# A change to a kernel

A Trainium2 kernel in raw Bass. Each change is traced through the code before it is run; then its result is given, and at the end why.

## The inputs

The reference program's inputs, by name, type and shape:

~~~text
x: float32 [8, 64, 128, 128]
L0_conv_row_in_w: float32 [256, 64]
L0_conv_row_conv_w: float32 [128, 1, 4]
L0_conv_row_conv_b: float32 [128]
L0_conv_row_xp_w: float32 [36, 128]
L0_conv_row_dt_w: float32 [128, 4]
L0_conv_row_dt_b: float32 [128]
L0_conv_row_A_log: float32 [128, 16]
L0_conv_row_D: float32 [128]
L0_conv_row_out_w: float32 [64, 128]
L0_conv_col_in_w: float32 [256, 64]
L0_conv_col_conv_w: float32 [128, 1, 4]
L0_conv_col_conv_b: float32 [128]
L0_conv_col_xp_w: float32 [36, 128]
L0_conv_col_dt_w: float32 [128, 4]
L0_conv_col_dt_b: float32 [128]
L0_conv_col_A_log: float32 [128, 16]
L0_conv_col_D: float32 [128]
L0_conv_col_out_w: float32 [64, 128]
L0_conv_gn_w: float32 [64]
L0_conv_gn_b: float32 [64]
L1_conv_conv_w: float32 [64, 64]
L1_conv_conv_b: float32 [64]
~~~

## The kernel

This version passes the check below. Parts that the changes do not touch are left out, as marked.

~~~python
from contextlib import ExitStack
import concourse.bass as bass
from concourse import mybir
ALU = mybir.AluOpType
ACT = mybir.ActivationFunctionType
F32 = mybir.dt.float32
BF16 = mybir.dt.bfloat16
P = 128
TAPS = 4
# ... lines 10 to 17 stand in the diff
def unit_parts(unit):
    return (unit // 2) % 2, unit // 4, (2 * (unit % 2), 2 * (unit % 2) + 1)
def build(nc, x, inT, convT, xpT, xpdt, dtT, alog, chan, outT, gn, mixT, eye, sel, statesum, groupmean, out):
    B, C, H, W = x.shape
    DI = 2 * C
    L = W
    TOK = SEQS * L
    TILES = H // SEQS
# ... lines 26 to 31 stand in the diff
    GW = W + 2
    GR = HALF + 2
    HS_AT = GR * GW
    assert H == W == P and DI == P and HS_AT + GR * W <= XP
    with ExitStack() as ctx:
        def sb(name, shape, dt=F32):
            return ctx.enter_context(nc.sbuf_tensor(name, shape, dt))
        def sem(name):
# ... lines 40 to 46 stand in the diff
        Bb = sb("Bb", [P, 2, 2, TOK])
        Cb = sb("Cb", [P, 2, 2, TOK])
        tmp0 = sb("tmp0", [P, 2, TOK])
# ... lines 50 to 59 stand in the diff
        B_w = sb("B_w", [P, 2, P])
        C_w = sb("C_w", [P, 2, P])
        D_w = sb("D_w", [P, 2, P])
        out_w = sb("out_w", [P, 2, C])
        A_s = sb("A_s", [P, 2, STATES])
        chan_s = sb("chan_s", [P, 2, 3])
        gn_s = sb("gn_s", [P, 3])
        sel_s = sb("sel_s", [3 * 32, 4, P], BF16)
        sum_s = sb("sum_s", [P, 4, 32])
        mean_s = sb("mean_s", [P, P])
        mix_s = sb("mix_s", [P, P])
        stats = sb("stats", [P, PIX // 512, 6])
        st = sb("st", [P, 16])
        pd = ctx.enter_context(nc.psum_tensor("pd", [P, 2, 2, 512], F32))
        pu = ctx.enter_context(nc.psum_tensor("pu", [P, 2, 512], F32))
        py = ctx.enter_context(nc.psum_tensor("py", [P, 512], F32))
        pre = ctx.enter_context(nc.psum_tensor("pre", [P, 512], F32))
# ... lines 77 to 82 left out
        delta_ready = sem("delta_ready")
        du_ready = sem("du_ready")
        hc_used = sem("hc_used")
        conv_ready = sem("conv_ready")
        z_ready = sem("z_ready")
# ... lines 88 to 94 stand in the diff
        z_step = sem("z_step")
        dpre_read = sem("dpre_read")
        sp_step = sem("sp_step")
        split_step = sem("split_step")
        bc_read = sem("bc_read")
        mulb_done = sem("mulb_done")
        scan_done = sem("scan_done")
        conv_read = sem("conv_read")
        z_read = sem("z_read")
        u_ready = sem("u_ready")
        zs_ready = sem("zs_ready")
        gate_done = sem("gate_done")
# ... lines 107 to 109 left out
        du_made = sem("du_made")
        drest_done = sem("drest_done")
        dparts_ready = sem("dparts_ready")
        xrec_done = sem("xrec_done")
        mulc_done = sem("mulc_done")
# ... lines 115 to 131 left out
        stored = sem("stored")
        ST = 1088
        def scratch(o, at, n):
# ... lines 135 to 141 stand in the diff
        eye_t = xrec[:, 2 * ST:2 * ST + P]
        mix_t = xrec[:, 2 * ST + P:2 * ST + 2 * P]
        sel_t = xrec[0:3 * 32, 2 * ST + 2 * P:2 * ST + 6 * P]
        def window(o, i, odd, shift):
            if o == 0:
                at = (i * SEQS + (HALF if odd else 0) + PAD) * S + PAD + shift
                return xp[:, bass.ds(at, SEQS * S)].rearrange("p (s w) -> p s w", w=S)[:, :, 0:L]
            at = i * 2 * SEQS + (SEQS if odd else 0) + PAD + (PAD + shift) * S
            return xp[:, bass.ds(at, L * S)].rearrange("p (t w) -> p w t", w=S)[:, 0:SEQS, :]
        def tokens(ap, backward):
            a = ap.rearrange("p (s t) -> p s t", s=SEQS)
            return a[:, :, L - 1::-1] if backward else a
# ... lines 154 to 161 left out
            return g_all[:, 1 + c * CR:1 + (c + 1) * CR, 1:1 + W]
        def phases(eng, start, body, flush):
            with eng.Fori(0, B) as b:
# ... lines 165 to 175 stand in the diff
        block = ctx.enter_context(nc.Block())
        @block.sync
        def _(sp):
            for o in range(2):
                for h in range(2):
                    sp.dma_start(in_t[o][C * h:C * h + C, :], inT[o]).then_inc(loaded, 16)
                sp.dma_start(cw_t[o], convT[o].partition_broadcast(P)).then_inc(loaded, 16)
                sp.dma_start(xp_t[o], xpT[o]).then_inc(loaded, 16)
# ... lines 184 to 187 left out
                sp.dma_start(out_w[:, o, :], outT[o]).then_inc(loaded, 16)
            for h in range(2):
                sp.dma_start(gn_s[C * h:C * h + C, :], gn).then_inc(loaded, 16)
                sp.dma_start(mix_t[C * h:C * h + C, 0:C], mixT).then_inc(loaded, 16)
            sp.dma_start(eye_t, eye).then_inc(loaded, 16)
            sp.dma_start(sel_t, sel).then_inc(loaded, 16)
            sp.dma_start(sum_s[:].rearrange("p j m -> p (j m)"), statesum).then_inc(loaded, 16)
            sp.dma_start(mean_s[:], groupmean).then_inc(loaded, 16)
            def interior(lo, shift):
                at = PAD * S + PAD - shift
                a = xp[lo:lo + C, at:at + H * S].rearrange("p (r w) -> p r w", w=S)
                return a[:, :, 0:W]
            def load_ring(n, first):
                for j in range(4):
                    if j > (1 if first else 0):
                        sp.wait_ge(du_ready, n * UNITS + 4 * j - 4)
                    for t in range(2):
                        if j == 0:
                            sp.wait_ge((dparts_ready, uparts_ready)[t], n + 1)
# ... lines 207 to 209 left out
            def tiles(n0):
                load_ring(n0, True)
                with sp.Fori(1, TILES) as i:
                    load_ring(n0 + i, False)
            with sp.Fori(0, B) as b:
# ... lines 215 to 219 left out
                sp.dma_start(interior(C, 1), image).then_inc(x_loaded, 16)
                tiles(b * PER_IMAGE)
                sp.wait_ge(z_ready, b * PER_IMAGE + TILES)
                sp.dma_start(interior(C, S), image).then_inc(x_loaded, 16)
                tiles(b * PER_IMAGE + TILES)
                sp.wait_ge(z_ready, b * PER_IMAGE + PER_IMAGE)
                for h in range(2):
                    sp.dma_start(g_all[C * h:C * h + C, 1:1 + HALF, 1:1 + W],
                                 image[:, HALF * h:HALF * h + HALF, :]).then_inc(g_loaded, 16)
                sp.wait_ge(g_done, b * 8 + 8)
                sp.dma_start(g_all[0:C, GR - 1, 1:1 + W], g_all[C:P, 1, 1:1 + W]).then_inc(halo_loaded, 16)
                sp.dma_start(g_all[C:P, 0, 1:1 + W], g_all[0:C, GR - 2, 1:1 + W]).then_inc(halo_loaded, 16)
                result = out[bass.ds(b, 1)].rearrange("a c h w -> (a c) (h w)")
                for c in range(4):
                    sp.wait_ge(final_done, b * 16 + 4 * c + 4)
                    for h in range(2):
                        sp.dma_start(result[:, h * PIX + c * (PIX // 4):h * PIX + (c + 1) * (PIX // 4)],
                                     xrec[C * h:C * h + C, c * (PIX // 4):(c + 1) * (PIX // 4)]
# ... lines 238 to 241 left out
        def _(pe):
            pe.wait_ge(loaded, 16 * N_LOADS)
            for o in range(2):
                if o == 1:
# ... lines 246 to 271 stand in the diff
                if unit % 4 == 0:
                    pe.wait_ge(ring_loaded[tensor][j % 2], n * 96 + 48 * (j // 2) + 48)
                for k, q in enumerate(quads):
# ... lines 275 to 313 stand in the diff
                    mm.then_inc(out_ready, 1)
            def start(b, o, n0):
# ... lines 316 to 375 stand in the diff
                pe.matmul(pre[:, 0:2], mean_s[:], st[:, 0:2], start=True, stop=True).then_inc(gm_ready, 1)
                for c in range(PIX // 512):
                    if c % 4 == 0:
# ... lines 379 to 381 left out
                    for r in range(3):
                        mm = pe.matmul(pd[:, (c // 2) % 2, c % 2, :], mix_s[:],
                                       rows_all[:, SEQS * c + r:SEQS * c + r + SEQS, :],
                                       start=(r == 0), stop=(r == 2))
                    mm.then_inc(mix_ready, 1)
        @block.scalar
        def _(act):
# ... lines 389 to 393 left out
            def exps(o, n, unit, first):
                _, j, quads = unit_parts(unit)
                act.wait_ge(delta_ready, n * UNITS + unit + 1)
                if not (first and unit < 2):
                    act.wait_ge(scan_done, n * UNITS + unit - 1)
                for k, q in enumerate(quads):
                    v = pd[:, unit % 2, k, :].rearrange("p (s t) -> p s t", s=SEQS)
                    ins = act.activation(decay[:, unit % 2, k, :, 1:L], v[:, :, 1:L], ACT.Exp,
                                         scale=A_s[:, o, 4 * j + q:4 * j + q + 1])
                ins.then_inc(exp_done, 1)
            def silu_sigmoid(m, step):
                t0, t1 = tmp0[:].rearrange("p d t -> p (d t)"), tmp1[:].rearrange("p d t -> p (d t)")
                if step == 0:
                    act.wait_ge(conv_read, m * 2 + 2)
                    act.activation(t1, t0, ACT.Exp, scale=-1.0).then_inc(silu_step, 1)
                elif step == 1:
                    act.wait_ge(silu_step, m * 3 + 1)
                    act.activation(t1, t1, ACT.Ln, bias=1.0).then_inc(silu_step, 1)
                else:
                    act.wait_ge(silu_step, m * 3 + 2)
                    act.activation(t1, t1, ACT.Exp, scale=-1.0).then_inc(silu_step, 1)
            def z_sigmoid(m, step):
                zin, zout = tmp2[:, 0, :], tmp2[:, 1, :]
                if step == 0:
                    act.wait_ge(z_read, m + 1)
                    act.activation(zout, zin, ACT.Exp, scale=-1.0).then_inc(z_step, 1)
                elif step == 1:
                    act.wait_ge(z_step, m * 3 + 1)
                    act.activation(zout, zout, ACT.Ln, bias=1.0).then_inc(z_step, 1)
                else:
                    act.wait_ge(z_step, m * 3 + 2)
                    act.activation(zout, zout, ACT.Exp, scale=-1.0).then_inc(z_step, 1)
            def read_dpre(o, m, d):
# ... lines 427 to 433 stand in the diff
                    act.activation(t0, t0, ACT.Exp, scale=-1.0).then_inc(sp_step, 1)
                elif step == 1:
# ... lines 436 to 442 stand in the diff
                if step == 0:
                    for t in range(2):
                        for k in range(2):
                            act.wait_ge(ring_loaded[t][k], m * 96)
                    act.wait_ge(delta_made, m + 1)
                elif step == 1:
                    act.wait_ge(du_made, m + 1)
                else:
                    act.wait_ge((drest_done, urest_done)[tensor], m + 1)
                whole = ((delta, tmp1), (tmp2, tmp0))[part][tensor]
                act.activation(parts[:, part, tensor, :], whole[:].rearrange("p d t -> p (d t)"),
                               ACT.Copy).then_inc(split_step, 1)
            def read_bc(m, par, k):
                act.wait_ge(bc_ready, m * 4 + k + 1)
                act.activation((Bb, Cb)[k // 2][:, par, k % 2, :], pre[:, :], ACT.Copy).then_inc(bc_read, 1)
            def start(b, o, n0):
# ... lines 459 to 503 stand in the diff
                act.wait_ge(rstd_step, b * 2 + 1)
                act.activation(st[:, 7:8], st[:, 6:7], ACT.Exp, scale=-0.5).then_inc(rstd_step, 1)
# ... lines 506 to 518 left out
        def _(dve):
# ... lines 520 to 524 left out
            for o in range(2):
                for m, (lower, upper) in enumerate(((0, 1), (2, 3), (3, 2), (1, 0))):
                    for h, tap in ((0, lower), (1, upper)):
# ... lines 528 to 534 stand in the diff
                dve.tensor_scalar(out_w[:, o, :], out_w[:, o, :], 0.25, None, ALU.mult)
                dve.wait_ge(w_exp, o + 1)
                dve.tensor_scalar(A_s[:, o, :], A_s[:, o, :], -1.0, None, ALU.mult)
                dve.wait_ge(w_pe, o + 1)
                dve.tensor_copy(dt_w[:, o, :], pre[:, 0:P]).then_inc(w_dve, 1)
            dve.tensor_copy(sel_s[:].rearrange("p j m -> p (j m)"), sel_t)
            for h in range(2):
                r = slice(C * h, C * h + C)
                ins = dve.tensor_scalar(mix_s[r, C * h:C * h + C], mix_t[r, 0:C], 1.0 / 9.0, None, ALU.mult)
            ins.then_inc(w_dve, 1)
            dve.wait_ge(w_dve, 3)
            def mulb(n, par, unit, first):
                d = unit_parts(unit)[0]
# ... lines 548 to 561 stand in the diff
                dve.wait_ge(conv_ready, m * 2 + d + 1)
# ... lines 563 to 582 stand in the diff
            def log1p(m):
                dve.wait_ge(corr_done, m + 1)
                dve.tensor_tensor(tmp1[:], tmp1[:], tmp2[:], ALU.subtract).then_inc(log_done, 1)
# ... lines 586 to 594 stand in the diff
                                  ALU.subtract).then_inc(drest_done, 1)
            def delta_last(m):
                dve.wait_ge(split_step, m * 4 + 3)
                dve.tensor_tensor(parts[:, 2, 0, :].rearrange("p (d t) -> p d t", d=2), tmp2[:],
                                  parts[:, 1, 0, :].rearrange("p (d t) -> p d t", d=2),
                                  ALU.subtract).then_inc(dparts_ready, 1)
            def read_out(o, m, i, odd):
                dve.wait_ge(out_ready, m + 1)
                if o == 0:
                    dve.tensor_copy(xrec[C * odd:C * odd + C, bass.ds(i * TOK, TOK)],
                                    pre[C * odd:C * odd + C, :]).then_inc(xrec_done, 1)
                else:
                    at = i * 2 * SEQS + (SEQS if odd else 0)
                    v = xrec[:].rearrange("p (r w) -> p r w", w=W)[:, :, bass.ds(at, SEQS)]
                    dve.tensor_tensor(v, v, pre[:, 0:SEQS * HALF].rearrange("p (s r) -> p r s", s=SEQS),
                                      ALU.add).then_inc(xrec_done, 1)
            def start(b, o, n0):
                if o == 0:
                    dve.wait_ge(final_done, b * 16)
                    for h in range(2):
                        r = slice(C * h, C * h + C)
                        dve.memset(xp[r, 0:PAD * S + PAD - h], 0.0)
                        at = (PAD + 1) * S - h
                        dve.memset(xp[r, at:at + (H - 1) * S].rearrange("p (r w) -> p r w", w=S)[:, :, 0:PAD], 0.0)
                        ins = dve.memset(xp[r, (H + PAD) * S - h:XP], 0.0)
                    ins.then_inc(pads_ready, 1)
                else:
                    dve.wait_ge(z_ready, b * PER_IMAGE + TILES)
                    dve.memset(xp[C:P, (H + PAD - 1) * S:(H + PAD) * S], 0.0).then_inc(pads_ready, 1)
                if o == 0:
                    dve.wait_ge(stored, b * 128)
                else:
# ... lines 627 to 673 stand in the diff
                for c in range(PIX // 512):
                    ins = dve.bn_stats(stats[:, c, :], xrec[:, c * 512:(c + 1) * 512])
# ... lines 676 to 681 left out
                dve.scalar_tensor_tensor(st[:, 1:2], st[:, 2:3], st[:, 2:3], st[:, 3:4], ALU.mult,
                                         ALU.add).then_inc(stat_done, 1)
                dve.wait_ge(gm_ready, b + 1)
                dve.tensor_copy(st[:, 2:4], pre[:, 0:2]).then_inc(stat_done, 1)
                dve.wait_ge(stat_done, b * 10 + 4)
                dve.tensor_tensor(st[:, 4:5], st[:, 2:3], st[:, 2:3], ALU.mult).then_inc(stat_done, 1)
# ... lines 688 to 692 left out
                dve.tensor_tensor(st[:, 8:9], st[:, 7:8], gn_s[:, 0:1], ALU.mult).then_inc(stat_done, 1)
                dve.wait_ge(stat_done, b * 10 + 8)
                dve.tensor_tensor(st[:, 9:10], st[:, 2:3], st[:, 8:9], ALU.mult).then_inc(stat_done, 1)
# ... lines 696 to 707 left out
                dve.tensor_tensor(g_all[0:C, 0, 1:1 + W], g_all[0:C, 1, 1:1 + W], g_all[0:C, 2, 1:1 + W], ALU.add)
                dve.tensor_tensor(g_all[C:P, GR - 1, 1:1 + W], g_all[C:P, GR - 2, 1:1 + W],
                                  g_all[C:P, GR - 3, 1:1 + W], ALU.add).then_inc(edge_done, 1)
                dve.wait_ge(edge_done, e0 + 1)
                dve.tensor_scalar(g_all[0:C, 0, 1:1 + W], g_all[0:C, 0, 1:1 + W], 0.5, None, ALU.mult)
                dve.tensor_scalar(g_all[C:P, GR - 1, 1:1 + W], g_all[C:P, GR - 1, 1:1 + W], 0.5, None,
                                  ALU.mult).then_inc(edge_done, 1)
# ... lines 715 to 720 left out
                dve.tensor_scalar(g_all[:, :, 0], g_all[:, :, 0], 0.5, None, ALU.mult)
                dve.tensor_scalar(g_all[:, :, GW - 1], g_all[:, :, GW - 1], 0.5, None, ALU.mult).then_inc(edge_done, 1)
# ... lines 723 to 730 left out
                for c in range(PIX // 512):
                    dve.wait_ge(mix_ready, b * 16 + c + 1)
                    dve.scalar_tensor_tensor(
                        xrec[:, c * 512:(c + 1) * 512].rearrange("p (r w) -> p r w", w=W),
                        pd[:, (c // 2) % 2, c % 2, :].rearrange("p (r w) -> p r w", w=W), gn_s[:, 2:3],
                        g_all[:, 1 + SEQS * c:1 + SEQS * c + SEQS, 1:1 + W], ALU.add, ALU.add).then_inc(final_done, 1)
        @block.gpsimd
        def _(pool):
            def mulc(n, par, unit, first):
                d = unit_parts(unit)[0]
# ... lines 741 to 750 stand in the diff
                                   ALU.subtract).then_inc(urest_done, 1)
            def du_last(m):
                pool.wait_ge(split_step, m * 4 + 4)
                pool.tensor_tensor(parts[:, 2, 1, :].rearrange("p (d t) -> p d t", d=2), tmp0[:],
# ... lines 755 to 770 stand in the diff
                    pool.tensor_tensor(chunk(xrec, c), chunk(xrec, c), chunk(sig_all, c), ALU.mult).then_inc(act_done, 1)
def kernel(**inputs):
# ... lines 773 to 778 left out
    di = a["L0_conv_row_D"].shape[0]
    c = a["x"].shape[1]
# ... lines 781 to 783 left out
    for q in range(4):
        sel[:, q, :] = (rows % 32)[:, None] == (8 * q + m // STATES)[None, :]
    statesum = np.zeros((P, 4, 32), np.float32)
    for j in range(4):
        statesum[:, j, :] = (8 * j + p // STATES)[:, None] == np.arange(32)[None, :]
# ... lines 789 to 791 left out
    ins = {
# ... lines 793 to 795 left out
        "xpT": both("xp_w", lambda w: w.T),
        "xpdt": both("xp_w", lambda w: w[:w.shape[0] - 2 * STATES]),
        "dtT": both("dt_w", lambda w: w.T),
        "alog": both("A_log", lambda w: w.reshape(-1, P).T),
        "chan": np.stack([both("conv_b", lambda w: w), both("dt_b", lambda w: w), both("D", lambda w: w)], -1),
        "outT": both("out_w", lambda w: w.T[place]),
# ... lines 802 to 810 left out
    for name, v in ins.items():
        v = np.ascontiguousarray(v)
        arrays[f"in_{name}_dram"] = v
        args.append(nc.dram_tensor(f"in_{name}_dram", v.shape, mybir.dt.from_np(v.dtype), kind="ExternalInput").ap())
# ... lines 815 to 818 left out
~~~

## The check

Each version is built for the chip and then run in the instruction-level simulator with its race detector on. The run must end, and the outputs must be finite and agree with the reference within bounds. A version can fail by a data race, a semaphore race, a deadlock, NaN or inf, wrong values, a read of memory that it has not written, or a refusal by the build. The simulator fills memory that was never written with NaN and refuses most reads of bytes that still belong to an earlier tile. The race detector takes semaphore waits and drains, with what follows from them, as order. Queue order serves between TensorE's matmuls and transposes, except in the row-tile case below; on another engine it does not order a compute instruction's write after an earlier compute instruction's read, whatever the distance. It also counts as data races, when nothing orders them, two engines on one PSUM bank and 32-partition quadrant, reads included; two matmuls from different row tiles of one tiling mode into one bank and quadrant; and two Pool instructions in which different Q7 cores both read or both write the same 16 partitions, the cores being counted from each operand's start partition. A wait on an engine's compute instruction covers its earlier compute instructions. Most reads of SBUF or PSUM bytes last written under another tensor's name are refused, padding included.

## Change 1, to the kernel above

~~~diff
--- before.py
+++ after.py
@@ -10,8 +10,7 @@
 STATES = 16
 SEQS = 4
 UNITS = 16
-SUMS = UNITS // 2
-BC_SLOTS = (10, 12, 13, 14)
+LAG = 5
 SILU_FLOOR = -44.0
 GN_GROUPS = 4
 GN_EPS = 1e-5
@@ -26,6 +25,7 @@
     PER_IMAGE = 2 * TILES
     HALF = H // 2
     PIX = HALF * W
+    XPW = xpT.shape[-1]
     S = W + TAPS - 1
     PAD = TAPS - 1
     XP = (H + 2 * PAD) * S + PAD
@@ -40,7 +40,7 @@
             return ctx.enter_context(nc.semaphore(name))
         xp = sb("xp", [P, XP])
         xrec = sb("xrec", [P, PIX])
-        u = sb("u", [P, 2, TOK])
+        u = sb("u", [P, 2, 2, TOK])
         delta = sb("delta", [P, 2, TOK])
         parts = sb("parts", [P, 3, 2, 2 * TOK], BF16)
         ring = sb("ring", [3 * 32, 2, 2, 2 * TOK], BF16)
@@ -50,10 +50,9 @@
         tmp1 = sb("tmp1", [P, 2, TOK])
         tmp2 = sb("tmp2", [P, 2, TOK])
         decay = sb("decay", [P, 2, 2, SEQS, L])
-        hid = sb("hid", [P, 2, 2, TOK])
-        hc = sb("hc", [P, 4, 2, TOK])
-        zs = sb("zs", [P, 2, TOK])
-        yg = sb("yg", [P, TOK])
+        hid = sb("hid", [P, 4, 2, TOK])
+        hc = sb("hc", [P, 2, 2, TOK])
+        zs = sb("zs", [P, TOK])
         conv_w = sb("conv_w", [P, 2, 4, P])
         z_w = sb("z_w", [P, 2, P])
         dt_w = sb("dt_w", [P, 2, P])
@@ -88,7 +87,6 @@
         dpre_ready = sem("dpre_ready")
         bc_ready = sem("bc_ready")
         out_ready = sem("out_ready")
-        skip_done = sem("skip_done")
         ring_loaded = [[sem(f"ring_loaded_{t}_{k}") for k in range(2)] for t in ("delta", "du")]
         exp_done = sem("exp_done")
         silu_step = sem("silu_step")
@@ -135,7 +133,7 @@
             return xrec[:, o * ST + at:o * ST + at + n]
         in_t = [scratch(o, 0, 256) for o in range(2)]
         cw_t = [scratch(o, 256, 512) for o in range(2)]
-        xp_t = [scratch(o, 768, 36) for o in range(2)]
+        xp_t = [scratch(o, 768, XPW) for o in range(2)]
         al_t = [scratch(o, 804, 16) for o in range(2)]
         xd_t = [scratch(o, 820, P) for o in range(2)]
         dt_t = [scratch(o, 948, P) for o in range(2)]
@@ -165,11 +163,13 @@
                 for o in range(2):
                     n0 = b * PER_IMAGE + o * TILES
                     start(b, o, n0)
-                    body(o, 0, n0, 0, True, False)
-                    with eng.Fori(0, TILES // 2 - 1) as k:
-                        body(o, k, n0 + 2 * k + 1, 1, False, False)
-                        body(o, k + 1, n0 + 2 * k + 2, 0, False, False)
-                    body(o, TILES // 2 - 1, n0 + TILES - 1, 1, False, True)
+                    body(o, 0, n0, 0, True, True, True)
+                    with eng.Fori(0, TILES // 2 - 2) as k:
+                        body(o, k, n0 + 2 * k + 1, 1, False, True, True)
+                        body(o, k + 1, n0 + 2 * k + 2, 0, False, True, True)
+                    body(o, TILES // 2 - 2, n0 + TILES - 3, 1, False, True, True)
+                    body(o, TILES // 2 - 1, n0 + TILES - 2, 0, False, False, True)
+                    body(o, TILES // 2 - 1, n0 + TILES - 1, 1, False, False, False)
                     flush(b, o, n0 + TILES - 1)
                     if o == 1:
                         yield b
@@ -246,26 +246,23 @@
                     pe.wait_ge(w_dve, 1)
                 pe.matmul(pre[:, 0:P], xd_t[o][0:4, :], dt_t[o][0:4, :], start=True, stop=True).then_inc(w_pe, 1)
             pe.wait_ge(w_dve, 3)
-            def conv(o, i, odd, m, direction):
+            def conv(o, i, odd, direction):
                 w = conv_w[:, o, 2 * direction:2 * direction + 2, :]
                 first, second = ((-3, -1), (0, 2))[direction]
                 pe.matmul(pre[:, :], w[:, 0, :], window(o, i, odd, first), start=True, stop=False)
                 pe.matmul(pre[:, :], w[:, 1, :], window(o, i, odd, second),
                           start=False, stop=True).then_inc(conv_ready, 1)
-            def fill_z(o, i, odd, m):
-                pe.wait_ge(conv_read, m * 2 + 2)
+            def fill_z(o, i, odd):
                 pe.matmul(pre[:, :], z_w[:, o, :], window(o, i, odd, 0), start=True, stop=True).then_inc(z_ready, 1)
-            def fill_dpre(o, m, direction):
-                if direction:
+            def fill_dpre(o, m, par, direction):
+                if direction == 0:
+                    pe.wait_ge(u_ready, m + 1)
+                else:
                     pe.wait_ge(dpre_read, m * 2 + 1)
-                pe.matmul(pre[:, :], dt_w[:, o, :], u[:, direction, :],
+                pe.matmul(pre[:, :], dt_w[:, o, :], u[:, par, direction, :],
                           start=True, stop=True).then_inc(dpre_ready, 1)
-            def fill_bc(o, m, k):
-                if k == 0:
-                    pe.wait_ge(dpre_read, m * 2 + 2)
-                else:
-                    pe.wait_ge(bc_read, m * 4 + k)
-                pe.matmul(pre[:, :], (B_w, C_w)[k // 2][:, o, :], u[:, k % 2, :],
+            def fill_bc(o, par, k):
+                pe.matmul(pre[:, :], (B_w, C_w)[k // 2][:, o, :], u[:, par, k % 2, :],
                           start=True, stop=True).then_inc(bc_ready, 1)
             def spread_one(n, unit, tensor, banks, ready):
                 d, j, quads = unit_parts(unit)
@@ -275,39 +272,34 @@
                     mm = pe.matmul(banks[:, k, :], sel_s[:, q, :], ring[:, j % 2, tensor, d * TOK:(d + 1) * TOK],
                                    start=True, stop=True)
                 mm.then_inc(ready, 1)
-            def spread(n, unit, with_delta, with_du, first):
-                if with_delta:
-                    if not (first and unit < 2):
-                        pe.wait_ge(exp_done, n * UNITS + unit - 1)
-                    spread_one(n, unit, 0, pd[:, unit % 2], delta_ready)
-                if with_du:
-                    if not (first and unit == 1):
-                        pe.wait_ge(mulb_done, n * UNITS + unit - 1)
-                    if unit == 0:
-                        spread_one(n - 1, UNITS - 1, 1, pu, du_ready)
-                    else:
-                        spread_one(n, unit - 1, 1, pu, du_ready)
-            def state_sum(n, c):
-                d, j = c % 2, c // 2
-                pe.wait_ge(mulc_done, n * UNITS + 2 * c + 2)
-                for q in range(4):
-                    mm = pe.matmul(py[32 * q:32 * q + 32, :], sum_s[:, j, :],
-                                   tokens(hc[:, (2 * c + q // 2) % 4, q % 2, :], d),
-                                   start=False, stop=(c == SUMS - 1), skip_group_check=True)
+            def spread_du(n, unit, first):
+                if not (first and unit == 0):
+                    pe.wait_ge(mulb_done, n * UNITS + unit)
+                spread_one(n, unit, 1, pu, du_ready)
+            def spread_delta(n, unit, first):
+                if not (first and unit < 2):
+                    pe.wait_ge(exp_done, n * UNITS + unit - 1)
+                spread_one(n, unit, 0, pd[:, unit % 2], delta_ready)
+            def state_sum(n, unit):
+                d, j, quads = unit_parts(unit)
+                pe.wait_ge(mulc_done, n * UNITS + unit + 1)
+                for k, q in enumerate(quads):
+                    mm = pe.matmul(py[32 * q:32 * q + 32, :], sum_s[:, j, :], tokens(hc[:, unit % 2, k, :], d),
+                                   start=False, stop=(unit >= UNITS - 2), skip_group_check=True)
                 mm.then_inc(hc_used, 1)
-            def skip_term(o, n, first):
+            def skip_term(o, n, par, first):
                 if not first:
                     pe.wait_ge(gate_done, n)
-                pe.matmul(py[:, :], D_w[:, o, :], u[:, 0, :], start=True, stop=False, skip_group_check=True)
-                pe.matmul(py[:, :], D_w[:, o, :], tokens(u[:, 1, :], 1), start=False, stop=False,
-                          skip_group_check=True).then_inc(skip_done, 1)
+                pe.matmul(py[:, :], D_w[:, o, :], u[:, par, 0, :], start=True, stop=False, skip_group_check=True)
+                pe.matmul(py[:, :], D_w[:, o, :], tokens(u[:, par, 1, :], 1), start=False, stop=False,
+                          skip_group_check=True)
             def fill_out(o, m, odd):
                 pe.wait_ge(gate_done, m + 1)
                 if o == 0:
-                    pe.matmul(pre[C * odd:C * odd + C, :], out_w[:, o, :], yg[:, :],
+                    pe.matmul(pre[C * odd:C * odd + C, :], out_w[:, o, :], zs[:, :],
                               start=True, stop=True).then_inc(out_ready, 1)
                 else:
-                    v = yg[:, :].rearrange("p (s t) -> p s t", s=SEQS)
+                    v = zs[:, :].rearrange("p (s t) -> p s t", s=SEQS)
                     for h in range(2):
                         mm = pe.matmul(pre[C * h:C * h + C, 0:SEQS * HALF], out_w[:, o, :],
                                        v[:, :, HALF * h:HALF * h + HALF], start=True, stop=True)
@@ -316,60 +308,70 @@
                 pe.wait_ge(x_loaded, b * 48 + (32 if o == 0 else 48))
                 pe.wait_ge(pads_ready, b * 2 + o + 1)
                 pe.wait_ge(xrec_done, n0)
-                conv(o, 0, 0, n0, 0)
+                conv(o, 0, 0, 0)
                 pe.wait_ge(conv_read, n0 * 2 + 1)
-                conv(o, 0, 0, n0, 1)
-                fill_z(o, 0, 0, n0)
-                pe.wait_ge(z_read, n0 + 1)
-                pe.wait_ge(u_ready, n0 + 1)
+                conv(o, 0, 0, 1)
+                pe.wait_ge(conv_read, n0 * 2 + 2)
                 for d in range(2):
-                    fill_dpre(o, n0, d)
+                    fill_dpre(o, n0, 0, d)
+                pe.wait_ge(dpre_read, n0 * 2 + 2)
                 for k in range(4):
-                    fill_bc(o, n0, k)
-            def body(o, k, n, par, first, last):
-                m, mpar, mi = n + 1, 1 - par, (k + 1 if par else k)
+                    if k:
+                        pe.wait_ge(bc_read, n0 * 4 + k)
+                    fill_bc(o, 0, k)
+                pe.wait_ge(bc_read, n0 * 4 + 4)
+                for d in range(2):
+                    conv(o, 0, 1, d)
+                    pe.wait_ge(conv_read, n0 * 2 + 3 + d)
+            def body(o, i, n, par, first, stage_a, stage_b):
+                m, mpar = n + 1, 1 - par
                 for s in range(UNITS):
-                    spread(n, s, True, not (first and s == 0), first)
-                    if not first:
-                        if s == 1:
-                            state_sum(n - 1, SUMS - 2)
-                        if s == 3:
-                            state_sum(n - 1, SUMS - 1)
-                        if s == 6:
-                            if last:
-                                pe.wait_ge(bc_read, n * 4 + 4)
-                            else:
-                                pe.wait_ge(z_read, m + 1)
-                            fill_out(o, n - 1, 1 - par)
-                    if not last:
-                        if s == 0:
-                            pe.wait_ge(bc_read, n * 4 + 4)
-                            conv(o, mi, mpar, m, 0)
-                        if s == 2:
-                            pe.wait_ge(conv_read, m * 2 + 1)
-                            conv(o, mi, mpar, m, 1)
-                        if s == 4:
-                            fill_z(o, mi, mpar, m)
-                        if s == 7:
-                            if first:
-                                pe.wait_ge(z_read, m + 1)
-                            else:
-                                pe.wait_ge(xrec_done, n)
-                            pe.wait_ge(u_ready, m + 1)
-                            fill_dpre(o, m, 0)
-                        if s == 8:
-                            fill_dpre(o, m, 1)
-                        if s in BC_SLOTS:
-                            fill_bc(o, m, BC_SLOTS.index(s))
-                    if s == 5:
-                        skip_term(o, n, first)
-                    if s % 2 and s >= 5:
-                        state_sum(n, (s - 5) // 2)
+                    if not (first and s == 0):
+                        spread_du(n if s else n - 1, (s - 1) % UNITS, first)
+                    spread_delta(n, s, first)
+                    if s == LAG:
+                        skip_term(o, n, par, first)
+                    if s >= LAG:
+                        state_sum(n, s - LAG)
+                    elif not first:
+                        state_sum(n - 1, UNITS + s - LAG)
+                    if stage_b and s == 4:
+                        if not first:
+                            pe.wait_ge(conv_read, m * 2 + 2)
+                        fill_dpre(o, m, mpar, 0)
+                    if stage_b and s == 5:
+                        fill_dpre(o, m, mpar, 1)
+                    if not first and s == 7:
+                        if stage_b:
+                            pe.wait_ge(dpre_read, m * 2 + 2)
+                        else:
+                            pe.wait_ge(z_read, n)
+                        fill_out(o, n - 1, mpar)
+                    if stage_b and s in (8, 9, 10, 11):
+                        if s > 8:
+                            pe.wait_ge(bc_read, m * 4 + s - 8)
+                        elif first:
+                            pe.wait_ge(dpre_read, m * 2 + 2)
+                        else:
+                            pe.wait_ge(xrec_done, n)
+                        fill_bc(o, mpar, s - 8)
+                    if s == 12:
+                        if stage_b:
+                            pe.wait_ge(bc_read, m * 4 + 4)
+                        else:
+                            pe.wait_ge(xrec_done, n)
+                        fill_z(o, i, par)
+                    if stage_a and s in (13, 14):
+                        if s == 13:
+                            pe.wait_ge(z_read, n + 1)
+                        else:
+                            pe.wait_ge(conv_read, (m + 1) * 2 + 1)
+                        conv(o, i + 1, par, s - 13)
             def flush(b, o, n):
-                spread(n + 1, 0, False, True, False)
-                state_sum(n, SUMS - 2)
-                state_sum(n, SUMS - 1)
-                pe.wait_ge(xrec_done, n)
+                spread_du(n, UNITS - 1, False)
+                for unit in range(UNITS - LAG, UNITS):
+                    state_sum(n, unit)
+                pe.wait_ge(z_read, n + 1)
                 fill_out(o, n, 1)
             for b in phases(pe, start, body, flush):
                 pe.wait_ge(stat_done, b * 10 + 3)
@@ -427,7 +429,7 @@
                 act.wait_ge(dpre_ready, m * 2 + d + 1)
                 act.activation(tmp0[:, d, :], pre[:, :], ACT.Abs, bias=chan_s[:, o, 1:2])
                 act.activation(delta[:, d, :], pre[:, :], ACT.Relu, bias=chan_s[:, o, 1:2]).then_inc(dpre_read, 1)
-            def softplus(m, step):
+            def softplus(m, step, body):
                 t0, t1, t2 = (t[:].rearrange("p d t -> p (d t)") for t in (tmp0, tmp1, tmp2))
                 if step == 0:
                     act.wait_ge(dpre_read, m * 2 + 2)
@@ -436,7 +438,8 @@
                     act.wait_ge(sp_step, m * 3 + 1)
                     act.activation(t1, t0, ACT.Ln, bias=1.0).then_inc(sp_step, 1)
                 else:
-                    act.wait_ge(zs_ready, m + 1)
+                    if body:
+                        act.wait_ge(zs_ready, m - 1)
                     act.activation(t2, t0, ACT.Identity, bias=1.0).then_inc(sp_step, 1)
             def split(m, step):
                 part, tensor = divmod(step, 2)
@@ -459,45 +462,43 @@
                 act.wait_ge(xrec_done, n0)
                 for step in range(3):
                     silu_sigmoid(n0, step)
-                for step in range(3):
-                    z_sigmoid(n0, step)
                 for d in range(2):
                     read_dpre(o, n0, d)
                 for step in range(3):
-                    softplus(n0, step)
+                    softplus(n0, step, False)
+                for k in range(4):
+                    read_bc(n0, 0, k)
                 for step in range(4):
                     split(n0, step)
-                for k in range(4):
-                    read_bc(n0, 0, k)
-            def body(o, k, n, par, first, last):
+                for step in range(3):
+                    silu_sigmoid(n0 + 1, step)
+            def body(o, i, n, par, first, stage_a, stage_b):
                 m, mpar = n + 1, 1 - par
                 for s in range(UNITS):
                     exps(o, n, s, first)
-                    if last:
-                        continue
-                    if 3 <= s <= 5:
-                        silu_sigmoid(m, s - 3)
-                    if s == 6:
-                        z_sigmoid(m, 0)
-                        z_sigmoid(m, 1)
-                    if s == 7:
-                        z_sigmoid(m, 2)
-                        read_dpre(o, m, 0)
-                    if s == 8:
-                        read_dpre(o, m, 1)
-                        softplus(m, 0)
-                    if s == 9:
-                        softplus(m, 1)
-                        softplus(m, 2)
-                    if s == 12:
-                        split(m, 0)
-                        split(m, 1)
-                    if s == 13:
-                        split(m, 2)
-                    if s == 14:
-                        split(m, 3)
-                    if s in BC_SLOTS:
-                        read_bc(m, mpar, BC_SLOTS.index(s))
+                    if stage_b:
+                        if s in (3, 4):
+                            read_dpre(o, m, s - 3)
+                        if s == 4:
+                            softplus(m, 0, True)
+                        if s == 5:
+                            softplus(m, 1, True)
+                            softplus(m, 2, True)
+                        if s in (7, 8, 9, 10):
+                            read_bc(m, mpar, s - 7)
+                        if s == 8:
+                            split(m, 0)
+                            split(m, 1)
+                        if s == 10:
+                            split(m, 2)
+                            split(m, 3)
+                    if 12 <= s <= 14:
+                        z_sigmoid(n, s - 12)
+                    if stage_a and s == 14:
+                        silu_sigmoid(m + 1, 0)
+                    if stage_a and s == 15:
+                        silu_sigmoid(m + 1, 1)
+                        silu_sigmoid(m + 1, 2)
             for b in phases(act, start, body, lambda b, o, n: None):
                 act.wait_ge(stat_done, b * 10 + 7)
                 act.activation(st[:, 6:7], st[:, 5:6], ACT.Ln).then_inc(rstd_step, 1)
@@ -528,7 +529,7 @@
                         r = slice(C * h, C * h + C)
                         dve.tensor_tensor(conv_w[r, o, m, :], in_t[o][r, 0:P], cw_t[o][r, tap * P:tap * P + P], ALU.mult)
                 dve.tensor_copy(z_w[0:C, o, :], in_t[o][0:C, P:2 * P])
-                for w, at in ((B_w, 4), (C_w, 4 + STATES)):
+                for w, at in ((B_w, XPW - 2 * STATES), (C_w, XPW - STATES)):
                     dve.tensor_copy(w[:, o, :].rearrange("p (c n) -> p c n", n=STATES),
                                     xp_t[o][:, at:at + STATES].unsqueeze(1).to_broadcast([P, P // STATES, STATES]))
                 dve.tensor_scalar(D_w[:, o, :], eye_t, chan_s[:, o, 2:3], None, ALU.mult)
@@ -548,14 +549,14 @@
                 if unit == 0:
                     dve.wait_ge(bc_read, n * 4 + 4)
                 dve.wait_ge(du_ready, n * UNITS + unit + 1)
-                if not (first and unit < 2):
-                    dve.wait_ge(mulc_done, n * UNITS + unit - 1)
-                dve.tensor_tensor(hid[:, unit % 2, :, :], pu[:, :, :],
+                if not (first and unit < 4):
+                    dve.wait_ge(mulc_done, n * UNITS + unit - 3)
+                dve.tensor_tensor(hid[:, unit % 4, :, :], pu[:, :, :],
                                   Bb[:, par, d, :].unsqueeze(1).to_broadcast([P, 2, TOK]), ALU.mult).then_inc(mulb_done, 1)
             def scan(n, unit):
                 dve.wait_ge(exp_done, n * UNITS + unit + 1)
                 dve.wait_ge(mulb_done, n * UNITS + unit + 1)
-                h = hid[:, unit % 2, :, :].rearrange("p g t -> p (g t)")
+                h = hid[:, unit % 4, :, :].rearrange("p g t -> p (g t)")
                 dve.tensor_tensor_scan(h, decay[:, unit % 2].rearrange("p g s t -> p (g s t)"), h, 0.0,
                                        ALU.mult, ALU.add).then_inc(scan_done, 1)
             def read_conv(o, m, d):
@@ -563,20 +564,14 @@
                 dve.wait_ge(uparts_ready, m)
                 dve.tensor_scalar(tokens(tmp0[:, d, :], 0), tokens(pre[:, :], d), chan_s[:, o, 0:1], SILU_FLOOR, ALU.add,
                                   ALU.max).then_inc(conv_read, 1)
-            def read_z(m):
+            def read_z(m, stage_b):
+                dve.wait_ge(dparts_ready, m + 1 + stage_b)
                 dve.wait_ge(z_ready, m + 1)
                 dve.tensor_scalar(tmp2[:, 0, :], pre[:, :], SILU_FLOOR, None, ALU.max).then_inc(z_read, 1)
-            def silu_u(m):
-                dve.wait_ge(silu_step, m * 3 + 3)
-                dve.wait_ge(skip_done, m)
-                dve.tensor_tensor(u[:], tmp0[:], tmp1[:], ALU.mult).then_inc(u_ready, 1)
-            def silu_z(m, par):
-                dve.wait_ge(z_step, m * 3 + 3)
-                dve.tensor_tensor(zs[:, par, :], tmp2[:, 0, :], tmp2[:, 1, :], ALU.mult).then_inc(zs_ready, 1)
-            def gate(m, par):
-                dve.wait_ge(hc_used, m * SUMS + SUMS)
+            def gate(m):
+                dve.wait_ge(hc_used, m * UNITS + UNITS)
                 dve.wait_ge(zs_ready, m + 1)
-                dve.tensor_tensor(yg[:, :], py[:, :], zs[:, par, :], ALU.mult).then_inc(gate_done, 1)
+                dve.tensor_tensor(zs[:, :], py[:, :], zs[:, :], ALU.mult).then_inc(gate_done, 1)
             def correction(m):
                 dve.wait_ge(sp_step, m * 3 + 3)
                 dve.scalar_tensor_tensor(tmp2[:], tmp2[:], -1.0, tmp0[:], ALU.add, ALU.subtract).then_inc(corr_done, 1)
@@ -586,9 +581,9 @@
             def make_delta(m):
                 dve.wait_ge(log_done, m + 1)
                 dve.tensor_tensor(delta[:], delta[:], tmp1[:], ALU.add).then_inc(delta_made, 1)
-            def make_du(m):
+            def make_du(m, par):
                 dve.wait_ge(delta_made, m + 1)
-                dve.tensor_tensor(tmp1[:], delta[:], u[:], ALU.mult).then_inc(du_made, 1)
+                dve.tensor_tensor(tmp1[:], delta[:], u[:, par], ALU.mult).then_inc(du_made, 1)
             def delta_rest(m):
                 dve.wait_ge(split_step, m * 4 + 1)
                 dve.tensor_tensor(tmp2[:], delta[:], parts[:, 0, 0, :].rearrange("p (d t) -> p d t", d=2),
@@ -627,47 +622,47 @@
                     dve.wait_ge(xrec_done, n0)
                 read_conv(o, n0, 0)
                 read_conv(o, n0, 1)
-                read_z(n0)
-                silu_u(n0)
-                silu_z(n0, 0)
-                for step in (correction, log1p, make_delta, make_du, delta_rest, delta_last):
-                    step(n0)
-            def body(o, k, n, par, first, last):
+                correction(n0)
+                log1p(n0)
+                make_delta(n0)
+                make_du(n0, 0)
+                delta_rest(n0)
+                delta_last(n0)
+                read_conv(o, n0 + 1, 0)
+                read_conv(o, n0 + 1, 1)
+                mulb(n0, 0, 0, True)
+            def body(o, i, n, par, first, stage_a, stage_b):
                 m, mpar = n + 1, 1 - par
                 for s in range(UNITS):
-                    mulb(n, par, s, first)
-                    if not last:
-                        if s == 0:
-                            read_conv(o, m, 0)
-                        if s == 2:
-                            read_conv(o, m, 1)
-                        if s == 4:
-                            read_z(m)
+                    if s < UNITS - 1:
+                        mulb(n, par, s + 1, first)
+                    elif stage_b:
+                        mulb(m, mpar, 0, False)
+                    if stage_b:
                         if s == 5:
-                            silu_u(m)
+                            correction(m)
+                        if s == 6:
+                            make_delta(m)
                         if s == 8:
-                            silu_z(m, mpar)
+                            delta_rest(m)
+                    if not first and s == 2:
+                        gate(n - 1)
+                    if not first and s == 7:
+                        read_out(o, n - 1, i if par else i - 1, mpar)
+                    scan(n, s)
+                    if stage_b:
+                        if s == 5:
+                            log1p(m)
+                        if s == 6:
+                            make_du(m, mpar)
                         if s == 10:
-                            correction(m)
-                        if s == 11:
-                            make_delta(m)
-                        if s == 12:
-                            delta_rest(m)
-                    if not first:
-                        if s == 3:
-                            gate(n - 1, mpar)
-                        if s == 6:
-                            read_out(o, n - 1, k if par else k - 1, mpar)
-                    scan(n, s)
-                    if not last:
-                        if s == 10:
-                            log1p(m)
-                        if s == 11:
-                            make_du(m)
-                        if s == 13:
                             delta_last(m)
+                    if s == 11:
+                        read_z(n, stage_b)
+                    if stage_a and s in (12, 13):
+                        read_conv(o, m + 1, s - 12)
             def flush(b, o, n):
-                gate(n, 1)
+                gate(n)
                 read_out(o, n, TILES // 2 - 1, 1)
             for b in phases(dve, start, body, flush):
                 dve.wait_ge(xrec_done, b * PER_IMAGE + PER_IMAGE)
@@ -741,10 +736,16 @@
                 if unit == 0:
                     pool.wait_ge(bc_read, n * 4 + 4)
                 pool.wait_ge(scan_done, n * UNITS + unit + 1)
-                if not (first and unit < 4):
-                    pool.wait_ge(hc_used, n * SUMS + (unit - 4) // 2 + 1)
-                pool.tensor_tensor(hc[:, unit % 4], hid[:, unit % 2, :, :],
+                if not (first and unit < 2):
+                    pool.wait_ge(hc_used, n * UNITS + unit - 1)
+                pool.tensor_tensor(hc[:, unit % 2], hid[:, unit % 4, :, :],
                                    Cb[:, par, d, :].unsqueeze(1).to_broadcast([P, 2, TOK]), ALU.mult).then_inc(mulc_done, 1)
+            def silu_u(m, par):
+                pool.wait_ge(silu_step, m * 3 + 3)
+                pool.tensor_tensor(u[:, par], tmp0[:], tmp1[:], ALU.mult).then_inc(u_ready, 1)
+            def silu_z(m):
+                pool.wait_ge(z_step, m * 3 + 3)
+                pool.tensor_tensor(zs[:], tmp2[:, 0, :], tmp2[:, 1, :], ALU.mult).then_inc(zs_ready, 1)
             def du_rest(m):
                 pool.wait_ge(split_step, m * 4 + 2)
                 pool.tensor_tensor(tmp0[:], tmp1[:], parts[:, 0, 1, :].rearrange("p (d t) -> p d t", d=2),
@@ -755,16 +756,21 @@
                                    parts[:, 1, 1, :].rearrange("p (d t) -> p d t", d=2),
                                    ALU.subtract).then_inc(uparts_ready, 1)
             def start(b, o, n0):
+                silu_u(n0, 0)
                 du_rest(n0)
                 du_last(n0)
-            def body(o, k, n, par, first, last):
+                silu_u(n0 + 1, 1)
+            def body(o, i, n, par, first, stage_a, stage_b):
                 for s in range(UNITS):
                     mulc(n, par, s, first)
-                    if not last:
-                        if s == 11:
-                            du_rest(n + 1)
-                        if s == 12:
-                            du_last(n + 1)
+                    if stage_b and s == 7:
+                        du_rest(n + 1)
+                    if stage_b and s == 9:
+                        du_last(n + 1)
+                    if s == 13:
+                        silu_z(n)
+                    if stage_a and s == 15:
+                        silu_u(n + 2, par)
             for b in phases(pool, start, body, lambda b, o, n: None):
                 for c in range(8):
                     pool.wait_ge(gate_step, b * 24 + 3 * c + 3)
~~~

### Trace

1. The diff, in its order.
 - Constants: `SUMS` and `BC_SLOTS` go; `LAG = 5` comes.
 - `XPW = xpT.shape[-1]` replaces 36 in `xp_t` and sets the `B_w`/`C_w` offsets.
 - Buffers: `u` gains a parity, `hid` goes from 2 to 4 slots, `hc` from 4 to 2, `zs` to one, and `yg` is removed. `skip_done` is removed.
 - `phases`: body gets `stage_a` and `stage_b`; the loop is shortened, with three tail calls.
 - PE: conv two tiles ahead, dpre and bc one ahead, z in the current tile; `state_sum` per unit, lagging by 5. All share bank `pre`; `py`, `pd` and `pu` remain.
 - ACT: a new slot order, and `softplus` waits on `zs_ready`.
 - DVE: `mulb` runs one unit ahead; `silu_u` and `silu_z` leave; `gate` works in place on `zs`.
 - Pool: gains `silu_u` and `silu_z`; new `hc_used` thresholds.

2. Space and offsets. Per partition in KiB: `u` 4 to 8, `hid` 8 to 16, `hc` 16 to 8, `zs` 4 to 2, `yg` 2 to 0, a net of zero. `xpT` is transposed `xp_w`; with `XPW` 36, `XPW - 2 * STATES` is 4 and `XPW - STATES` is 20, the old values. Closed.

3. Trip counts. `TILES` is 128 // 4 = 32. The calls cover n0, then 14 pairs n0+1 to n0+28, then n0+29, n0+30, n0+31. Tile index is 2i+par: n0+29 has i=14, par=1, and n0+31 has i=15, par=1. `conv(o, i + 1, par, ...)` is tile n+2, last issued at n0+29 for n0+31. `read_out` of n-1 uses `i if par else i - 1`, which is right. Closed.

4. Reuse of `zs`. Can Pool overwrite `zs` while PE still reads it for `fill_out(n-1)`? `silu_z(n)` waits on `z_step`, that on `z_read`, that on `z_ready` from `fill_z` at PE s=12. `fill_out(n-1)` is at PE s=7, and a wait on an engine's compute instruction covers its earlier compute instructions. Closed.

5. Reuse of `tmp0`, `tmp1`, `tmp2`. `read_conv` of n+2 waits `uparts_ready` n+2, so `du_last(n+1)` is finished; that also covers the splits of `tmp0` and `tmp1`. `read_z` waits `dparts_ready` n+2, after `delta_last(n+1)` has read `tmp2`. `softplus` step 2 waits `zs_ready` m-1 = n, so `silu_z(n-1)` has read `tmp2`. In `start` that wait is absent, but `dpre_ready` follows `u_ready`, whose Pool instruction comes after the earlier `silu_z`. Closed.

6. New Pool operands: `silu_u` and `silu_z` read and write only SBUF tensors, on all 128 partitions, float32. The Trainium skill's PSUM page bars GpSimd from PSUM, and none is touched. `u[:, 0]` and `u[:, 1]` are written in `start` before any `fill_dpre`. Closed.

7. Order of `pre` on PE in a middle tile: dpre 0 (s=4), dpre 1 (s=5), out n-1 (s=7), bc 0 to 3 (s=8 to 11), z (s=12), conv 0 and 1 (s=13, 14). Each is preceded by a wait on the previous reader: `conv_read`, `dpre_read`, `dpre_read`, `xrec_done`, `bc_read`, `bc_read`, `z_read`, `conv_read`. No overwrite of an unread bank. Whether those waits can be met is the next matter.

8. What does PE slot s supply to DVE? `spread_du(n if s else n - 1, (s - 1) % UNITS, first)` makes unit s-1 at slot s. So after slot s, `du_ready` is n*16 + s. DVE slot s opens with `mulb(n, par, s + 1, first)`, which waits `du_ready, n * UNITS + unit + 1` = n*16 + s + 2. Thus DVE work placed in slot s after its `mulb` runs only once PE has entered slot s+2. A PE wait on such work must sit after the spread of slot s+2 or later.

9. That rule against each pair, for a non-first tile.
 - `gate(n-1)` is in DVE slot 2, needing PE slot 4. PE's `skip_term` waits `gate_done` at slot 5. The gate's `hc_used` n*16 comes from `state_sum(n-1, 15)` at PE slot 4. Met.
 - `read_z` is in DVE slot 11, needing the spread of PE slot 13. PE waits `z_read` in slot 13, after that spread. Met.
 - `read_conv` direction 0 is in DVE slot 12, needing slot 14; PE waits in slot 14 after the spread. Met.
 - `read_out(n-1)` is in DVE slot 7: `if not first and s == 7`. It needs the spread of PE slot 9. PE waits for it in slot 8: `pe.wait_ge(xrec_done, n)` before `fill_bc(o, mpar, 0)`. Not met.

10. Numbers for n = 1 (o = 0, b = 0). PE slot 7 issues `fill_out(0)`; `out_ready` becomes 1. PE slot 8 issues `spread_du(1, 7)`; `du_ready` becomes 16 + 8 = 24. It then issues the delta spread and `state_sum(1, 3)`, and stops at `xrec_done >= 1`. DVE slot 7 starts with `mulb(1, 1, 8)`, which waits `du_ready >= 16 + 8 + 1 = 25`. The 25th increment is `spread_du(1, 8)` at PE slot 9, behind the stopped wait. `read_out(o, 0, 0, 0)`, the instruction that brings `xrec_done` to 1, is behind that `mulb` on DVE.

11. Could anything else release either side? The printed increments of `xrec_done` are the two branches of `read_out`, one per tile; nothing earlier makes it 1. `du_ready` is incremented only through `spread_du`. The Trainium skill's TensorE page lets PE pull only LDWEIGHTS ahead, with matmuls in program order, and says the VectorE queue is strict FIFO. So PE slot 9 cannot pass slot 8, nor `read_out` pass `mulb`.

12. Does the run get as far as tile 1, slot 8? In the first tile slot 8 takes `elif first` and waits `dpre_read` 4, given by ACT slots 3 and 4. `split(m, 0)` at ACT slot 8 needs `ring_loaded` m*96, whose last load waits `du_ready` n*16+8, supplied at PE slot 8. `mulb(6)` needs `mulc` of unit 2, which needs `hc_used` 1 from PE slot 5; PE is there. `delta_rest` at DVE slot 8 needs `split(m, 0)`, behind `read_bc` 1, filled at PE slot 9, which waits only on ACT slot 7. Tile 0 therefore drains, and tile 1 reaches slot 8.

13. Remaining places. The last tile of a phase waits `xrec_done` at PE slot 12, which obeys the rule, and `flush` waits `z_read` n+1 after DVE slot 11; neither repairs tile 1. `hid` slot reuse waits on `mulc` four units back, and `hc` reuse on `hc_used` two units back; both counts agree with the increments.

14. Weighing. The traced buffer reuses are ordered and space is unchanged. One fault is certain on every schedule: in tile 1, PE slot 8 waits for `read_out(0)`, while DVE holds it behind `mulb` of unit 8, which waits for PE slot 9. No race was found in what precedes it. The forecast is a hang.

Verdict before the run: it deadlocks (chance of passing: 4 in 100).

### Result

The version deadlocked.

~~~text
DeadlockException: Deadlock detected!
simulate(): machine quiescent with 11 timeline(s) still parked — deadlock:
  Core 0: PE waits for DVE, DVE waits for PE.
  The program has branches, so an instruction said to be still to come may never run.
  Core 0: PE is stuck at I-768 (Matmult, kernel.py:265): xrec_done (Sem138) is 0 and must be >= 1. DVE I-6253 (TensorCopy, kernel.py:599) would add 1, but comes 3 instructions after I-6250, where DVE is stuck; 11 more instructions would add to it.
  Core 0: DVE is stuck at I-6250 (EventSemaphore, just before kernel.py:554): du_ready (Sem107) is 24 and must be >= 25. PE I-411 (Matmult, kernel.py:272) adds 1 on each pass of its loop, and PE is stuck in that loop at I-768; 191 more instructions would add to it.
  Core 0: PL is stuck at I-8604 (TensorTensor, kernel.py:741): hc_used (Sem108) is 20 and must be >= 21. PE I-458 (Matmult, kernel.py:287) adds 1 on each pass of its loop, and PE is stuck in that loop at I-768; 191 more instructions would add to it.
  Core 0: ACT is stuck at I-3936 (Activation, kernel.py:460): bc_ready (Sem112) is 8 and must be >= 9. PE I-374 (Matmult, kernel.py:265) adds 1 on each pass of its loop, and PE is stuck in that loop at I-768; 47 more instructions would add to it.
  Core 0: SP is stuck at I-145 (DMACop
~~~

## Trying a fix

Step 9, with step 10's numbers, found it: PE waits for `xrec_done` 1, while DVE waits for `du_ready` 25 at 24. `read_out` must sit behind a `mulb` that PE slot 8 has already supplied. DVE slot 6 does that and keeps the order of `pre`.

~~~diff
--- before.py
+++ after.py
@@ -648,5 +648,5 @@
                     if not first and s == 2:
                         gate(n - 1)
-                    if not first and s == 7:
+                    if not first and s == 6:
                         read_out(o, n - 1, i if par else i - 1, mpar)
                     scan(n, s)
~~~

In slot 6 `mulb` takes unit 7 and needs `du_ready` n * 16 + 8, supplied by PE slot 8 before its `xrec_done` wait. `fill_out` is in PE slot 7 and waits for nothing later than DVE slot 4 or ACT slot 4. Counts and space stay. The risk is a second fault in the later slots, which the hang hid; the recounted waits there can be met, so a pass is likely. Chance of passing: 85 in 100.

The patched version passed the check.

The pass confirms that moving `read_out` to DVE slot 6 cures the hang and that the hang hid no second fault in the simulator. It proves nothing of a chip, where the patched version was not run. No wait is added. The patch takes back only the move of `read_out` from DVE slot 6 to slot 7: `mulb` still runs one unit ahead. The try's sentence that `fill_out` waits for nothing later than DVE slot 4 or ACT slot 4 holds for its own two waits, but not for PE slot 7 ahead of it: `spread_delta(n, 7)` waits for `exp_done` n * 16 + 6, which `exps` of unit 5 gives in ACT slot 5. That `exps` needs `scan_done` only up to unit 3, and so does not wait for `read_out`. The printed code shows no other PE wait that needs the same move.

## Why change 1 failed

The deciding rule is that work behind `mulb` in DVE slot s needs the spread of PE slot s + 2. It comes from the code's waits and the Trainium skill's TensorE page: matmuls keep program order and VectorE is strict FIFO. A chip would therefore hang too (not run).

Before the change, `read_out` in slot 6 followed `mulb` of unit 6, fed at the head of PE slot 7, ahead of the `xrec_done` wait there.

The trace in hindsight. The cause was right. Steps 8 to 10 decided it.

Step 6 is false: "`u[:, 0]` and `u[:, 1]` are written in `start` before any `fill_dpre`". `silu_u(n0 + 1, 1)` follows `du_last(n0)`, so `start`'s `fill_dpre` of n0 runs first. Those fills read only `u[:, 0]`, and the first body's `fill_dpre` waits for `u_ready`.

Step 12 is false in "which waits only on ACT slot 7": PE slot 9 of tile 0 also waits before that fill for `mulb_done` 8, `ring_loaded[1][0]` 96 and `mulc_done` 5, none of them an ACT slot 7 increment.

The first run settles that tile 0 drains.

To carry over. When a change moves an operation that waits for another engine a unit ahead, recompute for each later operation in that slot which slot of the producer it now needs. Check that the producer does not wait for that operation any earlier.
